# A change to a kernel

A Trainium2 kernel in Tile for eight cores. Each change is traced through the code before it is run; then its result is given, and at the end why.

## The inputs

From the reference program:

~~~python
kernel_name = 'mk_adj_ffn_d1_adj_r2_6ab273'
~~~

The reference program's inputs, by name, type and shape, before any split over the cores:

~~~text
x: bfloat16 [1354, 256]
adj: bfloat16 [1354, 1354]
L0_gnn_Wq: bfloat16 [256, 256]
L0_gnn_bq: bfloat16 [256]
L0_gnn_Wk: bfloat16 [256, 256]
L0_gnn_bk: bfloat16 [256]
L0_gnn_Wv: bfloat16 [256, 256]
L0_gnn_bv: bfloat16 [256]
L0_ffn_router_w: bfloat16 [256, 8]
L0_ffn_w1: bfloat16 [8, 256, 1024]
L0_ffn_b1: bfloat16 [8, 1024]
L0_ffn_w2: bfloat16 [8, 1024, 256]
L0_ffn_b2: bfloat16 [8, 256]
L0_ffn_gamma: bfloat16 [8, 256]
L0_ffn_beta: bfloat16 [8, 256]
~~~

## The kernel

This version passes the check below.

~~~python
import concourse.bass as bass
from concourse import mybir
AF = mybir.ActivationFunctionType
OP = mybir.AluOpType
AX = mybir.AxisListType
BF = mybir.dt.bfloat16
F32 = mybir.dt.float32
U32 = mybir.dt.uint32
ET = mybir.EngineType
N, D, F, E = 1354, 256, 1024, 8
NT = 11
TC = 170
HB = 85
C = 64
def input_shard_spec():
    return {}
def kernel(tc, ins, outs):
    nc = tc.nc
    with tc.sbuf_pool(name="sb", bufs=1) as sb, tc.psum_pool(name="ps", bufs=1) as ps:
        with tc.manual_schedule(engines={ET.PE, ET.DVE, ET.Activation, ET.Pool, ET.SP}):
            res = body(tc, nc, ins, sb, ps)
        gather(tc, nc, sb, res, outs[0])
def gather(tc, nc, sb, res, out):
    every = sb.tile([HB, 8, 2 * D], BF, name="every", tag="every")
    with tc.collective(replica_groups=[list(range(8))], shared_outs=[every[:]], sems=1) as cc:
        (recv,) = cc.sems
        inc = cc.remote_dma_broadcast_einops(every[:], res[:].rearrange("p h d -> p (h d)"), remote_sem=recv,
                                             repeat="R p f -> S p R f")
        cc.wait_inc(recv, inc, acquire=[every[:]])
    nc.sync.dma_start(out=out[:7 * TC, :].rearrange("(r h p) d -> p r h d", h=2, p=HB),
                      in_=every[:, :7, :].rearrange("p r (h d) -> p r h d", h=2))
    dup = 8 * TC - N
    nc.scalar.dma_start(out=out[7 * TC:N - HB, :], in_=every[dup:, 7, :D])
    nc.scalar.dma_start(out=out[N - HB:, :], in_=every[:, 7, D:])
def body(tc, nc, ins, sb, ps):
    V, S, G, T = nc.vector, nc.scalar, nc.gpsimd, nc.tensor
    def st(shape, dt=F32, name=None, bufs=1):
        return sb.tile(shape, dt, name=name, tag=name, bufs=bufs)
    nbuf = {"A": 2, "B": 4, "C": 1, "D": 1}
    def pt(tag, dt=F32):
        w = 512 if dt == F32 else 1024
        return ps.tile([128, w], dt, name="ps_" + tag + ("f" if dt == F32 else "h"), tag=tag, bufs=nbuf[tag])
    x_sb = st([128, NT, D], BF, "x_sb")
    adj = st([HB, 2, NT * 128], BF, "adj")
    xo = st([HB, 2, D], BF, "xo")
    wq = st([128, 2, D], BF, "wq")
    wk = st([128, 2, D], BF, "wk")
    wv = st([128, 2, D], BF, "wv")
    G.memset(x_sb[64:128, NT - 1, :], 0.0)
    G.memset(adj[:, :, N:], -1e30)
    def ldx(a, b):
        nc.sync.dma_start(out=x_sb[:, a:b, :], in_=ins["x"][a * 128:b * 128, :].rearrange("(t p) d -> p t d", p=128))
    ldx(0, 4)
    S.dma_start(out=wk[:], in_=ins["L0_gnn_Wk"].rearrange("(t p) d -> p t d", p=128))
    ldx(4, 8)
    S.dma_start(out=wq[:], in_=ins["L0_gnn_Wq"].rearrange("(t p) d -> p t d", p=128))
    pid = nc.sync.partition_id()
    start = nc.s_assert_within(pid * TC - (pid // 7) * (8 * TC - N), 0, N - TC,
                                skip_runtime_bounds_check_because="pid is in range(8)")
    nc.sync.dma_start(out=xo[:], in_=ins["x"][bass.ds(start, TC), :].rearrange("(h p) d -> p h d", p=HB))
    ldx(8, 10)
    S.preload_act_table_set("natural_log_exp_and_others")
    nc.sync.dma_start(out=x_sb[:N - 1280, 10, :], in_=ins["x"][1280:N, :])
    nc.sync.dma_start(out=adj[:, :, :N], in_=ins["adj"][bass.ds(start, TC), :].rearrange("(h p) j -> p h j", p=HB))
    S.dma_start(out=wv[:], in_=ins["L0_gnn_Wv"].rearrange("(t p) d -> p t d", p=128))
    rows = st([80, 128], BF, "rows")
    S.dma_start(out=rows[0:64, :], in_=ins["L0_ffn_b1"].rearrange("e (t p) -> (e t) p", p=128))
    b1r = st([128, E, 128], BF, "b1r")
    G.memset(b1r[:], 0.0)
    S.dma_start(out=b1r[0:4, :, :], in_=ins["L0_ffn_b1"][:, :F // 2].rearrange("e (t p) -> t e p", p=128))
    w1, w2 = [], []
    for e in range(E):
        w1.append(st([128, 2, F], BF, f"w1_{e}"))
        w2.append(st([128, 8, D], BF, f"w2_{e}"))
        nc.sync.dma_start(out=w1[e][:], in_=ins["L0_ffn_w1"][e].rearrange("(t p) f -> p t f", p=128))
        nc.sync.dma_start(out=w2[e][:], in_=ins["L0_ffn_w2"][e].rearrange("(t p) d -> p t d", p=128))
    ones = st([128, 512], BF, "ones")
    V.memset(ones[:], 1.0)
    epa = st([128, 1], F32, "epa")
    V.memset(epa[:], 1e-5)
    epb = st([128, 1], F32, "epb")
    V.memset(epb[:], 1e-6)
    onf = st([128, 128], F32, "onf")
    V.memset(onf[:], 1.0 / D)
    idf = st([128, 128], F32, "idf")
    G.memset(idf[:], 0.0)
    G.affine_select(out=idf[:], in_=idf[:], compare_op=OP.not_equal, fill=1.0, base=0,
                    pattern=[[-1, 128]], channel_multiplier=1)
    idb = st([128, 128], BF, "idb")
    V.tensor_copy(out=idb[:], in_=idf[:])
    id2 = st([HB, HB], BF, "id2")
    V.tensor_scalar(out=id2[:], in0=idf[:HB, :HB], scalar1=2.0, scalar2=None, op0=OP.mult)
    nid = st([HB, HB], F32, "nid")
    V.tensor_scalar(out=nid[:], in0=idf[:HB, :HB], scalar1=-1.0, scalar2=None, op0=OP.mult)
    bqc = st([128, 2], BF, "bqc")
    G.dma_start(out=bqc[:], in_=ins["L0_gnn_bq"].rearrange("(t p) -> p t", p=128))
    rw = st([128, 2, E], BF, "rw")
    G.dma_start(out=rw[:], in_=ins["L0_ffn_router_w"].rearrange("(t p) e -> p t e", p=128))
    bvc = st([128, 2], BF, "bvc")
    G.dma_start(out=bvc[:], in_=ins["L0_gnn_bv"].rearrange("(t p) -> p t", p=128))
    bv = st([1, D], BF, "bv")
    G.dma_start(out=bv[:], in_=ins["L0_gnn_bv"].rearrange("(o d) -> o d", o=1))
    G.dma_start(out=rows[64:80, :], in_=ins["L0_ffn_b2"].rearrange("e (t p) -> (e t) p", p=128))
    gam = st([E, D], BF, "gam")
    G.dma_start(out=gam[:], in_=ins["L0_ffn_gamma"][:, :])
    bet = st([E, D], BF, "bet")
    G.dma_start(out=bet[:], in_=ins["L0_ffn_beta"][:, :])
    acc = pt("D")
    def W(n, cols=512):
        for _ in range(n):
            T.matmul(out=acc[:, :cols], lhsT=ones[:, :128], rhs=ones[:, :cols], start=True, stop=True,
                     skip_group_check=True)
    def rstd(o, var, eps):
        S.activation(out=o, in_=var, func=AF.Ln, bias=eps)
        S.activation(out=o, in_=o, func=AF.Exp, scale=-0.5)
    class LN:
        def __init__(self, src, n, parts, name):
            self.src, self.n, self.parts = src, n, parts
            self.bs = st([parts, n, 6], F32, name + "_bs")
            self.mv = st([parts, n, 2], F32, name + "_mv")
            self.rs = st([parts, n], F32, name + "_rs")
            self.nm = st([parts, n], F32, name + "_nm")
        def stat(self, *idx):
            for i in idx:
                V.bn_stats(out=self.bs[:, i, :], in_=self.src[:, i, :])
        def aggr(self):
            for i in range(self.n):
                V.bn_aggr(out=self.mv[:, i, :], in_=self.bs[:, i, :])
        def stats(self):
            self.stat(*range(self.n))
            self.aggr()
        def rstd(self):
            rstd(self.rs[:], self.mv[:, :, 1], epa[:self.parts, :])
        def nmr(self):
            G.tensor_tensor(out=self.nm[:], in0=self.mv[:, :, 0], in1=self.rs[:], op=OP.mult)
            G.tensor_scalar(out=self.nm[:], in0=self.nm[:], scalar1=-1.0, scalar2=None, op0=OP.mult)
        def norm(self, eng, out, i):
            if eng == "A":
                S.activation(out=out, in_=self.src[:, i, :], func=AF.Identity, bias=self.nm[:, i:i + 1],
                             scale=self.rs[:, i:i + 1])
            else:
                (V if eng == "V" else G).tensor_scalar(out=out, in0=self.src[:, i, :], scalar1=self.mv[:, i, 0:1],
                                                       scalar2=self.rs[:, i:i + 1], op0=OP.subtract, op1=OP.mult)
    xn = st([128, NT, D], BF, "xn")
    xnT = st([128, 2, NT * 128], BF, "xnT")
    lg0 = LN(x_sb[:, 0:4, :], 4, 128, "ln0")
    lg1 = LN(x_sb[:, 4:8, :], 4, 128, "ln1")
    lg2 = LN(x_sb[:, 8:11, :], 3, 128, "ln2")
    lgo = LN(xo, 2, HB, "lno")
    xno = st([HB, 2, D], BF, "xno")
    xnoT = st([128, 2, TC], BF, "xnoT")
    def norm(lg, a, i, eng):
        lg.norm(eng, xn[:, a + i, :], i)
    def tr(a, n):
        p = pt("A", BF)
        for i in range(n):
            for dt in range(2):
                T.transpose(out=p[:, dt * 512 + i * 128:dt * 512 + (i + 1) * 128],
                            in_=xn[:, a + i, dt * 128:(dt + 1) * 128], identity=idb[:])
        return p
    def ev(p, a, n, eng):
        o = xnT[:, :, a * 128:(a + n) * 128]
        i = p[:].rearrange("p (t j) -> p t j", t=2)[:, :, :n * 128]
        V.tensor_copy(out=o, in_=i) if eng == "V" else S.copy(out=o, in_=i)
    W(8)
    lg0.stats()
    lg1.stat(0, 1)
    lgo.stats()
    gm = st([128, 2, D], BF, "gm")
    pg = pt("C")
    for dt in range(2):
        for ot in range(2):
            T.matmul(out=pg[:, dt * D:(dt + 1) * D], lhsT=wq[:, ot, dt * 128:(dt + 1) * 128], rhs=wk[:, ot, :],
                     start=(ot == 0), stop=(ot == 1))
    W(2)
    lg0.rstd()
    lg0.nmr()
    norm(lg0, 0, 3, "G")
    norm(lg0, 0, 0, "V")
    norm(lg0, 0, 2, "V")
    norm(lg0, 0, 1, "A")
    S.mul(out=gm[:], in_=pg[:].rearrange("p (t d) -> p t d", t=2), mul=1.0 / 16)
    lgo.rstd()
    for h in range(2):
        lgo.norm("V", xno[:, h, :], h)
    lg1.stat(2, 3)
    lg1.aggr()
    p0 = tr(0, 2)
    ev(p0, 0, 2, "A")
    W(1)
    p1 = tr(2, 2)
    ev(p1, 2, 2, "A")
    p = pt("C", BF)
    for h in range(2):
        for dt in range(2):
            T.transpose(out=p[:, dt * 256 + h * 86:dt * 256 + h * 86 + HB],
                        in_=xno[:, h, dt * 128:(dt + 1) * 128], identity=idb[:HB, :HB])
    for h in range(2):
        V.tensor_copy(out=xnoT[:, :, h * HB:(h + 1) * HB],
                      in_=p[:, :512].rearrange("p (t i) -> p t i", t=2)[:, :, h * 86:h * 86 + HB])
    lg1.rstd()
    lg1.nmr()
    W(1)
    ptt = pt("C")
    for dt2 in range(2):
        for dt in range(2):
            T.matmul(out=ptt[:, dt2 * TC:(dt2 + 1) * TC], lhsT=gm[:, dt, dt2 * 128:(dt2 + 1) * 128],
                     rhs=xnoT[:, dt, :], start=(dt == 0), stop=(dt == 1))
    for dt in range(2):
        for ot in range(2):
            T.matmul(out=ptt[:, 2 * TC + dt:2 * TC + dt + 1], lhsT=wk[:, ot, dt * 128:(dt + 1) * 128],
                     rhs=bqc[:, ot:ot + 1], start=(ot == 0), stop=(ot == 1))
    lg2.stat(0, 1)
    norm(lg1, 4, 2, "G")
    norm(lg1, 4, 1, "A")
    kb = st([128, 2], F32, "kb")
    V.tensor_scalar(out=kb[:], in0=ptt[:, 2 * TC:2 * TC + 2], scalar1=1.0 / 16, scalar2=None, op0=OP.mult)
    tT = st([128, 2, TC], BF, "tT")
    V.tensor_scalar(out=tT[:, 0, :], in0=ptt[:, :TC], scalar1=kb[:, 0:1], scalar2=None, op0=OP.add)
    S.activation(out=tT[:, 1, :], in_=ptt[:, TC:2 * TC], func=AF.Identity, bias=kb[:, 1:2])
    norm(lg1, 4, 0, "V")
    lg2.stat(2)
    lg2.aggr()
    norm(lg1, 4, 3, "A")
    lg2.rstd()
    lg2.nmr()
    groups = [(0, 3), (3, 6), (6, 9), (9, 11)]
    sc = []
    mx4 = st([128, 4, TC], F32, "mx4")
    def sadj(b):
        t0, t1 = groups[b]
        p = pt("B")
        sc.append(p)
        for t in range(t0, t1):
            o = (t - t0) * TC
            for h in range(2):
                T.matmul(out=p[:, o + h * HB:o + (h + 1) * HB], lhsT=adj[:, h, t * 128:(t + 1) * 128], rhs=id2[:],
                         start=(t == t0 and h == 0), stop=False)
    def scores(b):
        t0, t1 = groups[b]
        for t in range(t0, t1):
            o = (t - t0) * TC
            for dt in range(2):
                T.matmul(out=sc[b][:, o:o + TC], lhsT=xnT[:, dt, t * 128:(t + 1) * 128], rhs=tT[:, dt, :],
                         start=False, stop=(t == t1 - 1 and dt == 1))
    def smax(b):
        t0, t1 = groups[b]
        V.tensor_reduce(out=mx4[:, b, :], in_=sc[b][:, :(t1 - t0) * TC].rearrange("p (t i) -> p i t", i=TC),
                        axis=AX.X, op=OP.max)
    def mmax(b, eng):
        eng.tensor_tensor(out=mx4[:, 0, :], in0=mx4[:, 0, :], in1=mx4[:, b, :], op=OP.max)
    for b in range(4):
        sadj(b)
    scores(0)
    W(1)
    p2 = tr(4, 2)
    ev(p2, 4, 2, "A")
    norm(lg2, 8, 0, "V")
    norm(lg2, 8, 1, "A")
    norm(lg2, 8, 2, "V")
    smax(0)
    W(1)
    p3 = tr(6, 2)
    ev(p3, 6, 2, "A")
    scores(1)
    p4 = tr(8, 2)
    ev(p4, 8, 2, "A")
    smax(1)
    mmax(1, V)
    p5 = tr(10, 1)
    ev(p5, 10, 1, "A")
    scores(2)
    smax(2)
    mmax(2, V)
    scores(3)
    smax(3)
    mmax(3, V)
    eq = st([128, 4, 128], BF, "eq")
    G.affine_select(out=eq[:], in_=ones[:, :].rearrange("p (q r) -> p q r", q=4), compare_op=OP.is_ge, fill=0.0,
                    base=0, pattern=[[128, 4], [1, 128]], channel_multiplier=-C)
    G.affine_select(out=eq[:], in_=eq[:], compare_op=OP.is_ge, fill=0.0, base=C - 1,
                    pattern=[[-128, 4], [-1, 128]], channel_multiplier=C)
    tri = st([HB, HB], BF, "tri")
    G.affine_select(out=tri[:], in_=ones[:HB, :HB], compare_op=OP.is_ge, fill=0.0, base=0,
                    pattern=[[1, HB]], channel_multiplier=-1)
    ioe = st([HB, E], F32, "ioe")
    G.iota(ioe[:], pattern=[[1, E]], base=0, channel_multiplier=0, allow_small_or_imprecise_dtypes=True)
    iot = st([HB, C, E], BF, "iot")
    G.iota(iot[:], pattern=[[1, C], [0, E]], base=1, channel_multiplier=0, allow_small_or_imprecise_dtypes=True)
    pb = pt("A")
    for h in range(2):
        T.matmul(out=pb[:HB, h * D:(h + 1) * D], lhsT=ones[0:1, :HB], rhs=bv[:], start=(h == 0), stop=False)
        T.matmul(out=pb[:HB, h * D:(h + 1) * D], lhsT=idb[:HB, :HB], rhs=xo[:, h, :], start=False, stop=(h == 1))
    xbv = st([HB, 2, D], F32, "xbv")
    S.copy(out=xbv[:], in_=pb[:HB, :].rearrange("p (h d) -> p h d", h=2))
    pc = pt("C")
    for dt in range(2):
        T.matmul(out=pc[:, 64:64 + E], lhsT=ones[:, :128], rhs=rw[:, dt, :], start=(dt == 0), stop=(dt == 1))
    T.matmul(out=pc[:, 128:208], lhsT=rows[:], rhs=idb[:80, :80], start=True, stop=True)
    rwc = st([128, 2, E], F32, "rwc")
    rwp = st([128, 2, 2, E], BF, "rwp")
    for dt in range(2):
        V.scalar_tensor_tensor(out=rwc[:, dt, :], in0=pc[:, 64:64 + E], scalar=-1.0 / D, in1=rw[:, dt, :],
                               op0=OP.mult, op1=OP.add)
    G.tensor_copy(out=rwp[:, :, 0, :], in_=rwc[:])
    G.tensor_tensor(out=rwp[:, :, 1, :], in0=rwc[:], in1=rwp[:, :, 0, :], op=OP.subtract)
    bcol = st([128, 80], F32, "bcol")
    S.copy(out=bcol[:], in_=pc[:, 128:208])
    pw = pt("A", BF)
    for dt in range(2):
        for ot in range(2):
            T.transpose(out=pw[:, dt * D + ot * 128:dt * D + (ot + 1) * 128],
                        in_=wv[:, ot, dt * 128:(dt + 1) * 128], identity=idb[:])
    for dt in range(2):
        for h in range(2):
            T.transpose(out=pw[:, 512 + dt * 256 + h * 86:512 + dt * 256 + h * 86 + HB],
                        in_=xo[:, h, dt * 128:(dt + 1) * 128], identity=idb[:HB, :HB])
    wvT = st([128, 2, D], BF, "wvT")
    S.copy(out=wvT[:], in_=pw[:, :2 * D].rearrange("p (t d) -> p t d", t=2))
    xoT = st([128, 2, 172], BF, "xoT")
    S.copy(out=xoT[:], in_=pw[:, 512:].rearrange("p (t i) -> p t i", t=2)[:, :, :172])
    pm_ = pt("A")
    for h in range(2):
        T.transpose(out=pm_[:HB, h * 128:(h + 1) * 128], in_=mx4[:, 0, h * HB:(h + 1) * HB], identity=idf[:])
    mx = st([HB, 2], F32, "mx")
    V.tensor_reduce(out=mx[:], in_=pm_[:HB, :256].rearrange("p (h j) -> p h j", h=2), axis=AX.X, op=OP.max)
    nmd = st([HB, 2, HB], BF, "nmd")
    V.tensor_tensor(out=nmd[:], in0=nid[:].unsqueeze(1).to_broadcast([HB, 2, HB]),
                    in1=mx[:].unsqueeze(2).to_broadcast([HB, 2, HB]), op=OP.mult)
    for dt in range(2):
        for ot in range(2):
            for k in range(2):
                T.matmul(out=pc[:, 16 + dt * E:16 + (dt + 1) * E], lhsT=wv[:, ot, dt * 128:(dt + 1) * 128],
                         rhs=rwp[:, ot, k, :], start=(ot == 0 and k == 0), stop=(ot == 1 and k == 1),
                         skip_group_check=True)
    for h in range(2):
        for dt in range(2):
            for k in range(2):
                o = pc[:HB, 32 + h * E:32 + (h + 1) * E]
                T.matmul(out=o, lhsT=xoT[:, dt, h * 86:h * 86 + HB], rhs=rwp[:, dt, k, :],
                         start=(dt == 0 and k == 0), stop=False, skip_group_check=True)
                T.matmul(out=o, lhsT=bvc[:, dt:dt + 1].to_broadcast([128, HB]), rhs=rwp[:, dt, k, :],
                         start=False, stop=(dt == 1 and k == 1), skip_group_check=True)
    wvr = st([128, 2, 2, E], BF, "wvr")
    wvp = pc[:, 16:32].rearrange("p (t e) -> p t e", t=2)
    V.tensor_copy(out=wvr[:, :, 0, :], in_=wvp)
    V.tensor_tensor(out=wvr[:, :, 1, :], in0=wvp, in1=wvr[:, :, 0, :], op=OP.subtract)
    xr = st([HB, 2, E], F32, "xr")
    V.tensor_copy(out=xr[:], in_=pc[:HB, 32:48].rearrange("p (h e) -> p h e", h=2))
    W(2)
    P = st([128, NT, TC], BF, "P")
    for b, (t0, t1) in enumerate(groups):
        n = t1 - t0
        T.matmul(out=sc[b][:, :n * TC], lhsT=ones[:HB, :128],
                 rhs=nmd[:].rearrange("p h i -> p (h i)").unsqueeze(1).to_broadcast([HB, n, TC]),
                 start=False, stop=True, skip_group_check=True)
        S.activation(out=P[:, t0:t1, :], in_=sc[b][:, :n * TC].rearrange("p (t i) -> p t i", i=TC), func=AF.Exp)
    pu = pt("A")
    def rowsum(b):
        for t in range(*groups[b]):
            for h in range(2):
                T.matmul(out=pc[:HB, h:h + 1], lhsT=P[:, t, h * HB:(h + 1) * HB], rhs=ones[:, 0:1],
                         start=(t == 0 and h == 0), stop=(t == NT - 1 and h == 1), skip_group_check=True)
    def uacc(b):
        for t in range(*groups[b]):
            for dt in range(2):
                T.matmul(out=pu[:, dt * TC:(dt + 1) * TC], lhsT=xn[:, t, dt * 128:(dt + 1) * 128], rhs=P[:, t, :],
                         start=(t == 0 and dt == 0), stop=(t == NT - 1 and dt == 1))
    W(1)
    uacc(0)
    rowsum(0)
    uacc(1)
    rowsum(1)
    uacc(2)
    rowsum(2)
    uacc(3)
    uT = st([128, 2, TC], BF, "uT")
    V.tensor_copy(out=uT[:, 0, :], in_=pu[:, :TC])
    S.copy(out=uT[:, 1, :], in_=pu[:, TC:2 * TC])
    rowsum(3)
    rinv = st([HB, 2], F32, "rinv")
    V.reciprocal(out=rinv[:], in_=pc[:HB, 0:2])
    for h in range(2):
        for dt in range(2):
            for k in range(2):
                T.matmul(out=pc[:HB, 48 + h * E:48 + (h + 1) * E], lhsT=uT[:, dt, h * HB:(h + 1) * HB],
                         rhs=wvr[:, dt, k, :], start=(dt == 0 and k == 0), stop=(dt == 1 and k == 1),
                         skip_group_check=True)
    pa = pt("A")
    for h in range(2):
        for dt in range(2):
            T.matmul(out=pa[:HB, h * D:(h + 1) * D], lhsT=uT[:, dt, h * HB:(h + 1) * HB], rhs=wvT[:, dt, :],
                     start=(dt == 0), stop=(dt == 1))
    gamb = st([128, 4, D], BF, "gamb")
    for q2 in range(2):
        p = pt("B")
        for k in range(2):
            T.matmul(out=p[:, k * D:(k + 1) * D], lhsT=eq[:E, 2 * q2 + k, :], rhs=gam[:], start=True, stop=True)
        S.copy(out=gamb[:, 2 * q2:2 * q2 + 2, :], in_=p[:].rearrange("p (t d) -> p t d", t=2))
    W(5)
    x1 = st([HB, 2, D], F32, "x1")
    lx = LN(x1, 2, HB, "lx")
    lgt = st([HB, 2, E], F32, "lgt")
    for h in range(2):
        V.scalar_tensor_tensor(out=lgt[:, h, :], in0=pc[:HB, 48 + h * E:48 + (h + 1) * E], scalar=rinv[:, h:h + 1],
                               in1=xr[:, h, :], op0=OP.mult, op1=OP.add)
    for h in range(2):
        V.scalar_tensor_tensor(out=x1[:, h, :], in0=pa[:HB, h * D:(h + 1) * D], scalar=rinv[:, h:h + 1],
                               in1=xbv[:, h, :], op0=OP.mult, op1=OP.add)
    lx.stats()
    v8 = st([HB, 2, 8], F32, "v8")
    i8 = st([HB, 2, 8], U32, "i8")
    for h in range(2):
        V.max(out=v8[:, h, :], in_=lgt[:, h, :])
    for h in range(2):
        V.max_index(out=i8[:, h, :], in_max=v8[:, h, :], in_values=lgt[:, h, :])
    lx.rstd()
    lx.nmr()
    xf = st([HB, 2, D], BF, "xf")
    lx.norm("A", xf[:, 0, :], 0)
    lx.norm("A", xf[:, 1, :], 1)
    mk = st([HB, 2, 2, E], BF, "mk")
    V.tensor_tensor(out=mk[:], in0=ioe[:].unsqueeze(1).unsqueeze(1).to_broadcast([HB, 2, 2, E]),
                    in1=i8[:, :, 0:2].rearrange("p h k -> p k h").unsqueeze(3).to_broadcast([HB, 2, 2, E]),
                    op=OP.is_equal)
    ms = st([HB, 2, E], BF, "ms")
    V.tensor_tensor(out=ms[:], in0=mk[:, 0], in1=mk[:, 1], op=OP.add)
    pp = pt("A")
    T.matmul(out=pp[:HB, 0:E], lhsT=tri[:], rhs=ms[:, 0, :], start=True, stop=True)
    T.matmul(out=pp[:HB, E:2 * E], lhsT=tri[:], rhs=ms[:, 1, :], start=True, stop=False)
    T.matmul(out=pp[:HB, E:2 * E], lhsT=ones[:HB, :HB], rhs=ms[:, 0, :], start=False, stop=True)
    pm = st([HB, 2, E], BF, "pm")
    V.tensor_tensor(out=pm[:], in0=pp[:HB, :2 * E].rearrange("p (h e) -> p h e", h=2), in1=ms[:], op=OP.mult)
    sel = st([HB, 2, C, E], BF, "sel")
    for h in range(2):
        V.tensor_tensor(out=sel[:, h], in0=iot[:], in1=pm[:, h, :].unsqueeze(1).to_broadcast([HB, C, E]),
                        op=OP.is_equal)
    W(3)
    xs = st([128, 2, E, C], BF, "xs")
    for dt in range(2):
        p = pt("B")
        for h in range(2):
            T.matmul(out=p[:], lhsT=xf[:, h, dt * 128:(dt + 1) * 128], rhs=sel[:, h].rearrange("p c e -> p (c e)"),
                     start=(h == 0), stop=(h == 1))
        i = p[:].rearrange("p (c e) -> p e c", e=E)
        if dt == 0:
            V.tensor_copy(out=xs[:, dt], in_=i)
        else:
            S.copy(out=xs[:, dt], in_=i)
    xsb = st([128, 2, E, C], BF, "xsb")
    for dt in range(2):
        G.tensor_tensor(out=xsb[:, dt], in0=xs[:, dt],
                        in1=bcol[:, 64:80].rearrange("p (e t) -> p t e", t=2)[:, dt, :].unsqueeze(2).to_broadcast([128, E, C]),
                        op=OP.add)
    dl = st([HB, 2], F32, "dl")
    V.tensor_tensor(out=dl[:], in0=v8[:, :, 1], in1=v8[:, :, 0], op=OP.subtract)
    V.tensor_tensor(out=dl[:], in0=dl[:], in1=lx.rs[:], op=OP.mult)
    g2 = st([HB, 2, 2], F32, "g2")
    ex = st([HB, 2], F32, "ex")
    S.activation(out=ex[:], in_=dl[:], func=AF.Exp)
    V.tensor_scalar(out=dl[:], in0=ex[:], scalar1=1.0, scalar2=None, op0=OP.add)
    V.reciprocal(out=g2[:, 0, :], in_=dl[:])
    V.tensor_tensor(out=g2[:, 1, :], in0=ex[:], in1=g2[:, 0, :], op=OP.mult)
    wm = st([HB, 2, 2, E], F32, "wm")
    G.tensor_tensor(out=wm[:], in0=mk[:], in1=g2[:].unsqueeze(3).to_broadcast([HB, 2, 2, E]), op=OP.mult)
    wt = st([HB, 2, E], BF, "wt")
    G.tensor_tensor(out=wt[:], in0=wm[:, 0], in1=wm[:, 1], op=OP.add)
    ws = st([HB, 2, E, C], BF, "ws")
    for h in range(2):
        G.tensor_tensor(out=ws[:, h], in0=sel[:, h].rearrange("p c e -> p e c"),
                        in1=wt[:, h, :].unsqueeze(2).to_broadcast([HB, E, C]), op=OP.mult)
    hTs, pzs, zts = {}, {}, {}
    def Hst(e):
        hT = hTs[e] = st([128, 8, C], BF, "hT", bufs=3)
        p = pt("B")
        T.matmul(out=p[:, :4 * C], lhsT=b1r[:, e, :], rhs=eq[:, 0:2, :].rearrange("p q r -> p (q r)"),
                 start=True, stop=False)
        for ft in (4, 5, 6, 7, 0, 1, 2, 3):
            for dt in range(2):
                T.matmul(out=p[:, ft * C:(ft + 1) * C], lhsT=w1[e][:, dt, ft * 128:(ft + 1) * 128],
                         rhs=xs[:, dt, e, :], start=False, stop=(ft == 3 and dt == 1))
        i = p[:].rearrange("p (t c) -> p t c", c=C)
        for ft in range(4, 8):
            S.activation(out=hT[:, ft, :], in_=i[:, ft, :], func=AF.Relu, bias=bcol[:, e * 8 + ft:e * 8 + ft + 1])
        V.tensor_scalar(out=hT[:, 0:4, :], in0=i[:, 0:4, :], scalar1=0.0, scalar2=None, op0=OP.max)
    def Zst(e):
        q, e2 = divmod(e, 2)
        if e2 == 0:
            pzs[q] = pt("A")
        pz, hT = pzs[q], hTs[e]
        for ft in range(8):
            for dt in range(2):
                o = dt * 128 + e2 * C
                T.matmul(out=pz[:, o:o + C], lhsT=w2[e][:, ft, dt * 128:(dt + 1) * 128], rhs=hT[:, ft, :],
                         start=(e2 == 0 and ft == 0 and dt == 0), stop=(e2 == 1 and dt == 1 and ft == 7))
        if e2 == 1:
            zT = zts[q] = st([128, 2, 2, C], BF, "zT", bufs=2)
            V.tensor_tensor(out=zT[:], in0=pz[:, :256].rearrange("p (t e c) -> p t e c", t=2, e=2),
                            in1=xsb[:, :, e - 1:e + 1, :], op=OP.add)
    zgs = {}
    def Tst(q):
        z = pt("C")
        zT = zts[q]
        for dt in range(2):
            T.matmul(out=z[:, dt * 128:(dt + 1) * 128], lhsT=zT[:, dt].rearrange("p e c -> p (e c)"), rhs=idb[:], start=True, stop=True)
        for h in range(2):
            T.matmul(out=z[:, 256 + h * HB:256 + (h + 1) * HB],
                     lhsT=ws[:, h, 2 * q:2 * q + 2, :].rearrange("p e c -> p (e c)"), rhs=idb[:HB, :HB],
                     start=True, stop=True)
        bs = st([128, 6], F32, "zbs", bufs=2)
        mv = st([128, 2], F32, "zmv", bufs=2)
        rs = st([128, 1], F32, "zrs", bufs=2)
        V.bn_stats(out=bs[:], in_=z[:, :D])
        V.bn_aggr(out=mv[:], in_=bs[:])
        rstd(rs[:], mv[:, 1:2], epb[:])
        zg = st([128, D], BF, "zg", bufs=2)
        V.scalar_tensor_tensor(out=zg[:], in0=z[:, :D], scalar=mv[:, 0:1], in1=gamb[:, q, :],
                               op0=OP.subtract, op1=OP.mult)
        wsT = st([128, TC], BF, "wsT", bufs=2)
        S.activation(out=wsT[:], in_=z[:, 256:256 + TC], func=AF.Copy, scale=rs[:])
        zgs[q] = zg, wsT
    def ACC(q):
        zg, wsT = zgs[q]
        for h in range(2):
            T.matmul(out=acc[:HB, h * D:(h + 1) * D], lhsT=wsT[:, h * HB:(h + 1) * HB], rhs=zg[:],
                     start=False, stop=(q == 3), skip_group_check=True)
    W(1)
    Hst(0)
    for h in range(2):
        T.matmul(out=acc[:HB, h * D:(h + 1) * D], lhsT=idf[:HB, :HB], rhs=x1[:, h, :],
                 start=(h == 0), stop=False, skip_group_check=True)
    Hst(1)
    Zst(0)
    p = pt("C")
    for h in range(2):
        T.matmul(out=p[:E, h * HB:(h + 1) * HB], lhsT=wt[:, h, :], rhs=idb[:HB, :HB], start=True, stop=True)
    wtT = st([E, TC], BF, "wtT")
    S.copy(out=wtT[:], in_=p[:E, :TC])
    Hst(2)
    Zst(1)
    for h in range(2):
        T.matmul(out=acc[:HB, h * D:(h + 1) * D], lhsT=wtT[:, h * HB:(h + 1) * HB], rhs=bet[:],
                 start=False, stop=False, skip_group_check=True)
    Hst(3)
    Zst(2)
    Tst(0)
    Hst(4)
    Zst(3)
    ACC(0)
    Hst(5)
    Zst(4)
    Tst(1)
    Hst(6)
    Zst(5)
    ACC(1)
    Hst(7)
    Zst(6)
    Tst(2)
    Zst(7)
    ACC(2)
    Tst(3)
    ACC(3)
    res = st([HB, 2, D], BF, "res")
    V.tensor_copy(out=res[:, 0, :], in_=acc[:HB, :D])
    S.copy(out=res[:, 1, :], in_=acc[:HB, D:])
    return res
~~~

## The check

Each version is built for the chip and then run in the instruction-level simulator with its race detector on. The run must end, and the outputs must be finite and agree with the reference within bounds. A version can fail by a data race, a semaphore race, a deadlock, NaN or inf, wrong values, a read of memory that it has not written, or a refusal by the build. The simulator fills memory that was never written with NaN and refuses most reads of bytes that still belong to an earlier tile. Tile gives a tile its slot at its first write; tiles of one tag take their slots in the order in which the code first writes them, while other ready work may be reordered; a deadlock over slots is found when the kernel is built.

## Change 1, to the kernel above

~~~diff
--- before.py
+++ after.py
@@ -46,7 +46,13 @@
     wq = st([128, 2, D], BF, "wq")
     wk = st([128, 2, D], BF, "wk")
     wv = st([128, 2, D], BF, "wv")
-    G.memset(x_sb[64:128, NT - 1, :], 0.0)
+    ones = st([128, 512], BF, "ones")
+    V.memset(ones[:], 1.0)
+    V.memset(x_sb[64:128, NT - 1, :], 0.0)
+    idf = st([128, 128], F32, "idf")
+    G.memset(idf[:], 0.0)
+    G.affine_select(out=idf[:], in_=idf[:], compare_op=OP.not_equal, fill=1.0, base=0,
+                    pattern=[[-1, 128]], channel_multiplier=1)
     G.memset(adj[:, :, N:], -1e30)
     def ldx(a, b):
         nc.sync.dma_start(out=x_sb[:, a:b, :], in_=ins["x"][a * 128:b * 128, :].rearrange("(t p) d -> p t d", p=128))
@@ -58,34 +64,25 @@
     start = nc.s_assert_within(pid * TC - (pid // 7) * (8 * TC - N), 0, N - TC,
                                 skip_runtime_bounds_check_because="pid is in range(8)")
     nc.sync.dma_start(out=xo[:], in_=ins["x"][bass.ds(start, TC), :].rearrange("(h p) d -> p h d", p=HB))
+    rw = st([128, 2, E], BF, "rw")
+    S.dma_start(out=rw[:], in_=ins["L0_ffn_router_w"].rearrange("(t p) e -> p t e", p=128))
     ldx(8, 10)
     S.preload_act_table_set("natural_log_exp_and_others")
     nc.sync.dma_start(out=x_sb[:N - 1280, 10, :], in_=ins["x"][1280:N, :])
     nc.sync.dma_start(out=adj[:, :, :N], in_=ins["adj"][bass.ds(start, TC), :].rearrange("(h p) j -> p h j", p=HB))
     S.dma_start(out=wv[:], in_=ins["L0_gnn_Wv"].rearrange("(t p) d -> p t d", p=128))
-    rows = st([80, 128], BF, "rows")
-    S.dma_start(out=rows[0:64, :], in_=ins["L0_ffn_b1"].rearrange("e (t p) -> (e t) p", p=128))
-    b1r = st([128, E, 128], BF, "b1r")
-    G.memset(b1r[:], 0.0)
-    S.dma_start(out=b1r[0:4, :, :], in_=ins["L0_ffn_b1"][:, :F // 2].rearrange("e (t p) -> t e p", p=128))
+    rows = st([64, 128], BF, "rows")
+    S.dma_start(out=rows[:], in_=ins["L0_ffn_b1"].rearrange("e (t p) -> (e t) p", p=128))
     w1, w2 = [], []
     for e in range(E):
         w1.append(st([128, 2, F], BF, f"w1_{e}"))
         w2.append(st([128, 8, D], BF, f"w2_{e}"))
         nc.sync.dma_start(out=w1[e][:], in_=ins["L0_ffn_w1"][e].rearrange("(t p) f -> p t f", p=128))
         nc.sync.dma_start(out=w2[e][:], in_=ins["L0_ffn_w2"][e].rearrange("(t p) d -> p t d", p=128))
-    ones = st([128, 512], BF, "ones")
-    V.memset(ones[:], 1.0)
     epa = st([128, 1], F32, "epa")
     V.memset(epa[:], 1e-5)
     epb = st([128, 1], F32, "epb")
     V.memset(epb[:], 1e-6)
-    onf = st([128, 128], F32, "onf")
-    V.memset(onf[:], 1.0 / D)
-    idf = st([128, 128], F32, "idf")
-    G.memset(idf[:], 0.0)
-    G.affine_select(out=idf[:], in_=idf[:], compare_op=OP.not_equal, fill=1.0, base=0,
-                    pattern=[[-1, 128]], channel_multiplier=1)
     idb = st([128, 128], BF, "idb")
     V.tensor_copy(out=idb[:], in_=idf[:])
     id2 = st([HB, HB], BF, "id2")
@@ -94,21 +91,15 @@
     V.tensor_scalar(out=nid[:], in0=idf[:HB, :HB], scalar1=-1.0, scalar2=None, op0=OP.mult)
     bqc = st([128, 2], BF, "bqc")
     G.dma_start(out=bqc[:], in_=ins["L0_gnn_bq"].rearrange("(t p) -> p t", p=128))
-    rw = st([128, 2, E], BF, "rw")
-    G.dma_start(out=rw[:], in_=ins["L0_ffn_router_w"].rearrange("(t p) e -> p t e", p=128))
     bvc = st([128, 2], BF, "bvc")
     G.dma_start(out=bvc[:], in_=ins["L0_gnn_bv"].rearrange("(t p) -> p t", p=128))
     bv = st([1, D], BF, "bv")
     G.dma_start(out=bv[:], in_=ins["L0_gnn_bv"].rearrange("(o d) -> o d", o=1))
-    G.dma_start(out=rows[64:80, :], in_=ins["L0_ffn_b2"].rearrange("e (t p) -> (e t) p", p=128))
-    gam = st([E, D], BF, "gam")
-    G.dma_start(out=gam[:], in_=ins["L0_ffn_gamma"][:, :])
-    bet = st([E, D], BF, "bet")
-    G.dma_start(out=bet[:], in_=ins["L0_ffn_beta"][:, :])
     acc = pt("D")
+    wb = [acc]
     def W(n, cols=512):
         for _ in range(n):
-            T.matmul(out=acc[:, :cols], lhsT=ones[:, :128], rhs=ones[:, :cols], start=True, stop=True,
+            T.matmul(out=wb[0][:, :cols], lhsT=ones[:, :128], rhs=ones[:, :cols], start=True, stop=True,
                      skip_group_check=True)
     def rstd(o, var, eps):
         S.activation(out=o, in_=var, func=AF.Ln, bias=eps)
@@ -172,24 +163,40 @@
         for ot in range(2):
             T.matmul(out=pg[:, dt * D:(dt + 1) * D], lhsT=wq[:, ot, dt * 128:(dt + 1) * 128], rhs=wk[:, ot, :],
                      start=(ot == 0), stop=(ot == 1))
-    W(2)
+    pc = pt("B")
+    for dt in range(2):
+        T.matmul(out=pc[:, 0:E], lhsT=ones[:, :128], rhs=rw[:, dt, :], start=(dt == 0), stop=(dt == 1))
+    T.matmul(out=pc[:, 64:128], lhsT=rows[:], rhs=idb[:64, :64], start=True, stop=True)
+    for dt in range(2):
+        for ot in range(2):
+            T.matmul(out=pc[:, 16 + dt:17 + dt], lhsT=wk[:, ot, dt * 128:(dt + 1) * 128],
+                     rhs=bqc[:, ot:ot + 1], start=(ot == 0), stop=(ot == 1))
+    W(5)
     lg0.rstd()
     lg0.nmr()
     norm(lg0, 0, 3, "G")
     norm(lg0, 0, 0, "V")
     norm(lg0, 0, 2, "V")
+    S.mul(out=gm[:], in_=pg[:].rearrange("p (t d) -> p t d", t=2), mul=1.0 / 16)
     norm(lg0, 0, 1, "A")
-    S.mul(out=gm[:], in_=pg[:].rearrange("p (t d) -> p t d", t=2), mul=1.0 / 16)
     lgo.rstd()
+    lg1.stat(2, 3)
     for h in range(2):
         lgo.norm("V", xno[:, h, :], h)
-    lg1.stat(2, 3)
     lg1.aggr()
+    rwc = st([128, 2, E], F32, "rwc")
+    rwp = st([128, 2, 2, E], BF, "rwp")
+    for dt in range(2):
+        V.scalar_tensor_tensor(out=rwc[:, dt, :], in0=pc[:, 0:E], scalar=-1.0 / D, in1=rw[:, dt, :],
+                               op0=OP.mult, op1=OP.add)
+    kb = st([128, 2], F32, "kb")
+    V.tensor_scalar(out=kb[:], in0=pc[:, 16:18], scalar1=1.0 / 16, scalar2=None, op0=OP.mult)
     p0 = tr(0, 2)
     ev(p0, 0, 2, "A")
-    W(1)
+    W(1, 256)
     p1 = tr(2, 2)
     ev(p1, 2, 2, "A")
+    W(1)
     p = pt("C", BF)
     for h in range(2):
         for dt in range(2):
@@ -200,30 +207,33 @@
                       in_=p[:, :512].rearrange("p (t i) -> p t i", t=2)[:, :, h * 86:h * 86 + HB])
     lg1.rstd()
     lg1.nmr()
-    W(1)
-    ptt = pt("C")
+    W(2)
+    tT = st([128, 2, TC], BF, "tT")
+    ptt = [pt("C"), pt("B")]
     for dt2 in range(2):
         for dt in range(2):
-            T.matmul(out=ptt[:, dt2 * TC:(dt2 + 1) * TC], lhsT=gm[:, dt, dt2 * 128:(dt2 + 1) * 128],
+            T.matmul(out=ptt[dt2][:, :TC], lhsT=gm[:, dt, dt2 * 128:(dt2 + 1) * 128],
                      rhs=xnoT[:, dt, :], start=(dt == 0), stop=(dt == 1))
-    for dt in range(2):
-        for ot in range(2):
-            T.matmul(out=ptt[:, 2 * TC + dt:2 * TC + dt + 1], lhsT=wk[:, ot, dt * 128:(dt + 1) * 128],
-                     rhs=bqc[:, ot:ot + 1], start=(ot == 0), stop=(ot == 1))
+    norm(lg1, 4, 2, "G")
     lg2.stat(0, 1)
-    norm(lg1, 4, 2, "G")
     norm(lg1, 4, 1, "A")
-    kb = st([128, 2], F32, "kb")
-    V.tensor_scalar(out=kb[:], in0=ptt[:, 2 * TC:2 * TC + 2], scalar1=1.0 / 16, scalar2=None, op0=OP.mult)
-    tT = st([128, 2, TC], BF, "tT")
-    V.tensor_scalar(out=tT[:, 0, :], in0=ptt[:, :TC], scalar1=kb[:, 0:1], scalar2=None, op0=OP.add)
-    S.activation(out=tT[:, 1, :], in_=ptt[:, TC:2 * TC], func=AF.Identity, bias=kb[:, 1:2])
+    V.tensor_scalar(out=tT[:, 0, :], in0=ptt[0][:, :TC], scalar1=kb[:, 0:1], scalar2=None, op0=OP.add)
+    S.activation(out=tT[:, 1, :], in_=ptt[1][:, :TC], func=AF.Identity, bias=kb[:, 1:2])
     norm(lg1, 4, 0, "V")
     lg2.stat(2)
     lg2.aggr()
     norm(lg1, 4, 3, "A")
     lg2.rstd()
     lg2.nmr()
+    b1r = st([128, E, 128], BF, "b1r")
+    G.memset(b1r[:], 0.0)
+    G.dma_start(out=b1r[0:4, :, :], in_=ins["L0_ffn_b1"][:, :F // 2].rearrange("e (t p) -> t e p", p=128))
+    gam = st([E, D], BF, "gam")
+    G.dma_start(out=gam[:], in_=ins["L0_ffn_gamma"][:, :])
+    rows2 = st([16, 128], BF, "rows2")
+    G.dma_start(out=rows2[:], in_=ins["L0_ffn_b2"].rearrange("e (t p) -> (e t) p", p=128))
+    bet = st([E, D], BF, "bet")
+    G.dma_start(out=bet[:], in_=ins["L0_ffn_beta"][:, :])
     groups = [(0, 3), (3, 6), (6, 9), (9, 11)]
     sc = []
     mx4 = st([128, 4, TC], F32, "mx4")
@@ -251,13 +261,13 @@
         eng.tensor_tensor(out=mx4[:, 0, :], in0=mx4[:, 0, :], in1=mx4[:, b, :], op=OP.max)
     for b in range(4):
         sadj(b)
+    W(1)
     scores(0)
-    W(1)
     p2 = tr(4, 2)
     ev(p2, 4, 2, "A")
     norm(lg2, 8, 0, "V")
+    norm(lg2, 8, 2, "V")
     norm(lg2, 8, 1, "A")
-    norm(lg2, 8, 2, "V")
     smax(0)
     W(1)
     p3 = tr(6, 2)
@@ -287,25 +297,10 @@
     G.iota(ioe[:], pattern=[[1, E]], base=0, channel_multiplier=0, allow_small_or_imprecise_dtypes=True)
     iot = st([HB, C, E], BF, "iot")
     G.iota(iot[:], pattern=[[1, C], [0, E]], base=1, channel_multiplier=0, allow_small_or_imprecise_dtypes=True)
-    pb = pt("A")
-    for h in range(2):
-        T.matmul(out=pb[:HB, h * D:(h + 1) * D], lhsT=ones[0:1, :HB], rhs=bv[:], start=(h == 0), stop=False)
-        T.matmul(out=pb[:HB, h * D:(h + 1) * D], lhsT=idb[:HB, :HB], rhs=xo[:, h, :], start=False, stop=(h == 1))
-    xbv = st([HB, 2, D], F32, "xbv")
-    S.copy(out=xbv[:], in_=pb[:HB, :].rearrange("p (h d) -> p h d", h=2))
-    pc = pt("C")
-    for dt in range(2):
-        T.matmul(out=pc[:, 64:64 + E], lhsT=ones[:, :128], rhs=rw[:, dt, :], start=(dt == 0), stop=(dt == 1))
-    T.matmul(out=pc[:, 128:208], lhsT=rows[:], rhs=idb[:80, :80], start=True, stop=True)
-    rwc = st([128, 2, E], F32, "rwc")
-    rwp = st([128, 2, 2, E], BF, "rwp")
-    for dt in range(2):
-        V.scalar_tensor_tensor(out=rwc[:, dt, :], in0=pc[:, 64:64 + E], scalar=-1.0 / D, in1=rw[:, dt, :],
-                               op0=OP.mult, op1=OP.add)
     G.tensor_copy(out=rwp[:, :, 0, :], in_=rwc[:])
     G.tensor_tensor(out=rwp[:, :, 1, :], in0=rwc[:], in1=rwp[:, :, 0, :], op=OP.subtract)
-    bcol = st([128, 80], F32, "bcol")
-    S.copy(out=bcol[:], in_=pc[:, 128:208])
+    bcol = st([128, 64], F32, "bcol")
+    S.copy(out=bcol[:], in_=pc[:, 64:128])
     pw = pt("A", BF)
     for dt in range(2):
         for ot in range(2):
@@ -315,11 +310,19 @@
         for h in range(2):
             T.transpose(out=pw[:, 512 + dt * 256 + h * 86:512 + dt * 256 + h * 86 + HB],
                         in_=xo[:, h, dt * 128:(dt + 1) * 128], identity=idb[:HB, :HB])
+    xoT = st([128, 2, 172], BF, "xoT")
+    S.copy(out=xoT[:], in_=pw[:, 512:].rearrange("p (t i) -> p t i", t=2)[:, :, :172])
     wvT = st([128, 2, D], BF, "wvT")
     S.copy(out=wvT[:], in_=pw[:, :2 * D].rearrange("p (t d) -> p t d", t=2))
-    xoT = st([128, 2, 172], BF, "xoT")
-    S.copy(out=xoT[:], in_=pw[:, 512:].rearrange("p (t i) -> p t i", t=2)[:, :, :172])
-    pm_ = pt("A")
+    pv = pt("A")
+    for dt in range(2):
+        for ot in range(2):
+            for k in range(2):
+                T.matmul(out=pv[:, dt * E:(dt + 1) * E], lhsT=wv[:, ot, dt * 128:(dt + 1) * 128],
+                         rhs=rwp[:, ot, k, :], start=(ot == 0 and k == 0), stop=(ot == 1 and k == 1),
+                         skip_group_check=True)
+    W(3)
+    pm_ = pt("C")
     for h in range(2):
         T.transpose(out=pm_[:HB, h * 128:(h + 1) * 128], in_=mx4[:, 0, h * HB:(h + 1) * HB], identity=idf[:])
     mx = st([HB, 2], F32, "mx")
@@ -327,27 +330,11 @@
     nmd = st([HB, 2, HB], BF, "nmd")
     V.tensor_tensor(out=nmd[:], in0=nid[:].unsqueeze(1).to_broadcast([HB, 2, HB]),
                     in1=mx[:].unsqueeze(2).to_broadcast([HB, 2, HB]), op=OP.mult)
-    for dt in range(2):
-        for ot in range(2):
-            for k in range(2):
-                T.matmul(out=pc[:, 16 + dt * E:16 + (dt + 1) * E], lhsT=wv[:, ot, dt * 128:(dt + 1) * 128],
-                         rhs=rwp[:, ot, k, :], start=(ot == 0 and k == 0), stop=(ot == 1 and k == 1),
-                         skip_group_check=True)
-    for h in range(2):
-        for dt in range(2):
-            for k in range(2):
-                o = pc[:HB, 32 + h * E:32 + (h + 1) * E]
-                T.matmul(out=o, lhsT=xoT[:, dt, h * 86:h * 86 + HB], rhs=rwp[:, dt, k, :],
-                         start=(dt == 0 and k == 0), stop=False, skip_group_check=True)
-                T.matmul(out=o, lhsT=bvc[:, dt:dt + 1].to_broadcast([128, HB]), rhs=rwp[:, dt, k, :],
-                         start=False, stop=(dt == 1 and k == 1), skip_group_check=True)
+    W(3)
     wvr = st([128, 2, 2, E], BF, "wvr")
-    wvp = pc[:, 16:32].rearrange("p (t e) -> p t e", t=2)
+    wvp = pv[:, :2 * E].rearrange("p (t e) -> p t e", t=2)
     V.tensor_copy(out=wvr[:, :, 0, :], in_=wvp)
     V.tensor_tensor(out=wvr[:, :, 1, :], in0=wvp, in1=wvr[:, :, 0, :], op=OP.subtract)
-    xr = st([HB, 2, E], F32, "xr")
-    V.tensor_copy(out=xr[:], in_=pc[:HB, 32:48].rearrange("p (h e) -> p h e", h=2))
-    W(2)
     P = st([128, NT, TC], BF, "P")
     for b, (t0, t1) in enumerate(groups):
         n = t1 - t0
@@ -355,87 +342,90 @@
                  rhs=nmd[:].rearrange("p h i -> p (h i)").unsqueeze(1).to_broadcast([HB, n, TC]),
                  start=False, stop=True, skip_group_check=True)
         S.activation(out=P[:, t0:t1, :], in_=sc[b][:, :n * TC].rearrange("p (t i) -> p t i", i=TC), func=AF.Exp)
-    pu = pt("A")
-    def rowsum(b):
-        for t in range(*groups[b]):
-            for h in range(2):
-                T.matmul(out=pc[:HB, h:h + 1], lhsT=P[:, t, h * HB:(h + 1) * HB], rhs=ones[:, 0:1],
-                         start=(t == 0 and h == 0), stop=(t == NT - 1 and h == 1), skip_group_check=True)
+    for h in range(2):
+        T.matmul(out=acc[:HB, h * D:(h + 1) * D], lhsT=ones[0:1, :HB], rhs=bv[:], start=(h == 0), stop=False,
+                 skip_group_check=True)
+        T.matmul(out=acc[:HB, h * D:(h + 1) * D], lhsT=idb[:HB, :HB], rhs=xo[:, h, :], start=False, stop=False,
+                 skip_group_check=True)
+    pu = [pt("A"), pt("A")]
+    prs = pt("C")
     def uacc(b):
         for t in range(*groups[b]):
             for dt in range(2):
-                T.matmul(out=pu[:, dt * TC:(dt + 1) * TC], lhsT=xn[:, t, dt * 128:(dt + 1) * 128], rhs=P[:, t, :],
-                         start=(t == 0 and dt == 0), stop=(t == NT - 1 and dt == 1))
-    W(1)
+                T.matmul(out=pu[dt][:, :TC], lhsT=xn[:, t, dt * 128:(dt + 1) * 128], rhs=P[:, t, :],
+                         start=(t == 0), stop=(t == NT - 1))
+            T.matmul(out=prs[:, :TC], lhsT=ones[:, :128], rhs=P[:, t, :], start=(t == 0), stop=(t == NT - 1))
     uacc(0)
-    rowsum(0)
-    uacc(1)
-    rowsum(1)
-    uacc(2)
-    rowsum(2)
-    uacc(3)
-    uT = st([128, 2, TC], BF, "uT")
-    V.tensor_copy(out=uT[:, 0, :], in_=pu[:, :TC])
-    S.copy(out=uT[:, 1, :], in_=pu[:, TC:2 * TC])
-    rowsum(3)
-    rinv = st([HB, 2], F32, "rinv")
-    V.reciprocal(out=rinv[:], in_=pc[:HB, 0:2])
+    pl = pt("B")
     for h in range(2):
         for dt in range(2):
             for k in range(2):
-                T.matmul(out=pc[:HB, 48 + h * E:48 + (h + 1) * E], lhsT=uT[:, dt, h * HB:(h + 1) * HB],
-                         rhs=wvr[:, dt, k, :], start=(dt == 0 and k == 0), stop=(dt == 1 and k == 1),
-                         skip_group_check=True)
-    pa = pt("A")
+                o = pl[:HB, h * E:(h + 1) * E]
+                T.matmul(out=o, lhsT=xoT[:, dt, h * 86:h * 86 + HB], rhs=rwp[:, dt, k, :],
+                         start=(h == 0 and dt == 0 and k == 0), stop=False, skip_group_check=True)
+                T.matmul(out=o, lhsT=bvc[:, dt:dt + 1].to_broadcast([128, HB]), rhs=rwp[:, dt, k, :],
+                         start=False, stop=False, skip_group_check=True)
+    uacc(1)
+    uacc(2)
+    uacc(3)
+    wb[0] = pt("B")
+    uT = st([128, 2, TC], BF, "uT")
+    rsi = st([128, TC], F32, "rsi")
+    V.reciprocal(out=rsi[:], in_=prs[:, :TC])
+    for dt in range(2):
+        V.tensor_tensor(out=uT[:, dt, :], in0=pu[dt][:, :TC], in1=rsi[:], op=OP.mult)
+    W(2)
     for h in range(2):
         for dt in range(2):
-            T.matmul(out=pa[:HB, h * D:(h + 1) * D], lhsT=uT[:, dt, h * HB:(h + 1) * HB], rhs=wvT[:, dt, :],
-                     start=(dt == 0), stop=(dt == 1))
+            for k in range(2):
+                T.matmul(out=pl[:HB, h * E:(h + 1) * E], lhsT=uT[:, dt, h * HB:(h + 1) * HB],
+                         rhs=wvr[:, dt, k, :], start=False, stop=(dt == 1 and k == 1 and h == 1), skip_group_check=True)
+    for h in range(2):
+        for dt in range(2):
+            T.matmul(out=acc[:HB, h * D:(h + 1) * D], lhsT=uT[:, dt, h * HB:(h + 1) * HB], rhs=wvT[:, dt, :],
+                     start=False, stop=(dt == 1), skip_group_check=True)
+    x1 = acc[:HB, :].rearrange("p (h d) -> p h d", h=2)
     gamb = st([128, 4, D], BF, "gamb")
     for q2 in range(2):
         p = pt("B")
         for k in range(2):
             T.matmul(out=p[:, k * D:(k + 1) * D], lhsT=eq[:E, 2 * q2 + k, :], rhs=gam[:], start=True, stop=True)
         S.copy(out=gamb[:, 2 * q2:2 * q2 + 2, :], in_=p[:].rearrange("p (t d) -> p t d", t=2))
-    W(5)
-    x1 = st([HB, 2, D], F32, "x1")
     lx = LN(x1, 2, HB, "lx")
-    lgt = st([HB, 2, E], F32, "lgt")
-    for h in range(2):
-        V.scalar_tensor_tensor(out=lgt[:, h, :], in0=pc[:HB, 48 + h * E:48 + (h + 1) * E], scalar=rinv[:, h:h + 1],
-                               in1=xr[:, h, :], op0=OP.mult, op1=OP.add)
-    for h in range(2):
-        V.scalar_tensor_tensor(out=x1[:, h, :], in0=pa[:HB, h * D:(h + 1) * D], scalar=rinv[:, h:h + 1],
-                               in1=xbv[:, h, :], op0=OP.mult, op1=OP.add)
-    lx.stats()
     v8 = st([HB, 2, 8], F32, "v8")
     i8 = st([HB, 2, 8], U32, "i8")
     for h in range(2):
-        V.max(out=v8[:, h, :], in_=lgt[:, h, :])
-    for h in range(2):
-        V.max_index(out=i8[:, h, :], in_max=v8[:, h, :], in_values=lgt[:, h, :])
-    lx.rstd()
-    lx.nmr()
-    xf = st([HB, 2, D], BF, "xf")
-    lx.norm("A", xf[:, 0, :], 0)
-    lx.norm("A", xf[:, 1, :], 1)
+        V.max(out=v8[:, h, :], in_=pl[:HB, h * E:(h + 1) * E])
+    for h in range(2):
+        V.max_index(out=i8[:, h, :], in_max=v8[:, h, :], in_values=pl[:HB, h * E:(h + 1) * E])
     mk = st([HB, 2, 2, E], BF, "mk")
     V.tensor_tensor(out=mk[:], in0=ioe[:].unsqueeze(1).unsqueeze(1).to_broadcast([HB, 2, 2, E]),
                     in1=i8[:, :, 0:2].rearrange("p h k -> p k h").unsqueeze(3).to_broadcast([HB, 2, 2, E]),
                     op=OP.is_equal)
     ms = st([HB, 2, E], BF, "ms")
     V.tensor_tensor(out=ms[:], in0=mk[:, 0], in1=mk[:, 1], op=OP.add)
+    lx.stats()
+    W(2)
     pp = pt("A")
     T.matmul(out=pp[:HB, 0:E], lhsT=tri[:], rhs=ms[:, 0, :], start=True, stop=True)
     T.matmul(out=pp[:HB, E:2 * E], lhsT=tri[:], rhs=ms[:, 1, :], start=True, stop=False)
     T.matmul(out=pp[:HB, E:2 * E], lhsT=ones[:HB, :HB], rhs=ms[:, 0, :], start=False, stop=True)
+    W(3)
+    lx.rstd()
+    lx.nmr()
+    xf = st([HB, 2, D], BF, "xf")
+    lx.norm("A", xf[:, 0, :], 0)
+    lx.norm("A", xf[:, 1, :], 1)
+    p2c = pt("C")
+    T.matmul(out=p2c[:, :16], lhsT=rows2[:], rhs=idb[:16, :16], start=True, stop=True)
+    b2c = st([128, 16], F32, "b2c")
+    S.copy(out=b2c[:], in_=p2c[:, :16])
     pm = st([HB, 2, E], BF, "pm")
     V.tensor_tensor(out=pm[:], in0=pp[:HB, :2 * E].rearrange("p (h e) -> p h e", h=2), in1=ms[:], op=OP.mult)
     sel = st([HB, 2, C, E], BF, "sel")
     for h in range(2):
         V.tensor_tensor(out=sel[:, h], in0=iot[:], in1=pm[:, h, :].unsqueeze(1).to_broadcast([HB, C, E]),
                         op=OP.is_equal)
-    W(3)
     xs = st([128, 2, E, C], BF, "xs")
     for dt in range(2):
         p = pt("B")
@@ -450,7 +440,7 @@
     xsb = st([128, 2, E, C], BF, "xsb")
     for dt in range(2):
         G.tensor_tensor(out=xsb[:, dt], in0=xs[:, dt],
-                        in1=bcol[:, 64:80].rearrange("p (e t) -> p t e", t=2)[:, dt, :].unsqueeze(2).to_broadcast([128, E, C]),
+                        in1=b2c[:].rearrange("p (e t) -> p t e", t=2)[:, dt, :].unsqueeze(2).to_broadcast([128, E, C]),
                         op=OP.add)
     dl = st([HB, 2], F32, "dl")
     V.tensor_tensor(out=dl[:], in0=v8[:, :, 1], in1=v8[:, :, 0], op=OP.subtract)
@@ -472,17 +462,22 @@
     hTs, pzs, zts = {}, {}, {}
     def Hst(e):
         hT = hTs[e] = st([128, 8, C], BF, "hT", bufs=3)
-        p = pt("B")
-        T.matmul(out=p[:, :4 * C], lhsT=b1r[:, e, :], rhs=eq[:, 0:2, :].rearrange("p q r -> p (q r)"),
+        pa, pb = pt("B"), pt("B")
+        for ft in range(4, 8):
+            for dt in range(2):
+                T.matmul(out=pa[:, (ft - 4) * C:(ft - 3) * C], lhsT=w1[e][:, dt, ft * 128:(ft + 1) * 128],
+                         rhs=xs[:, dt, e, :], start=(ft == 4 and dt == 0), stop=(ft == 7 and dt == 1))
+        T.matmul(out=pb[:, :4 * C], lhsT=b1r[:, e, :], rhs=eq[:, 0:2, :].rearrange("p q r -> p (q r)"),
                  start=True, stop=False)
-        for ft in (4, 5, 6, 7, 0, 1, 2, 3):
+        for ft in range(4):
             for dt in range(2):
-                T.matmul(out=p[:, ft * C:(ft + 1) * C], lhsT=w1[e][:, dt, ft * 128:(ft + 1) * 128],
+                T.matmul(out=pb[:, ft * C:(ft + 1) * C], lhsT=w1[e][:, dt, ft * 128:(ft + 1) * 128],
                          rhs=xs[:, dt, e, :], start=False, stop=(ft == 3 and dt == 1))
-        i = p[:].rearrange("p (t c) -> p t c", c=C)
         for ft in range(4, 8):
-            S.activation(out=hT[:, ft, :], in_=i[:, ft, :], func=AF.Relu, bias=bcol[:, e * 8 + ft:e * 8 + ft + 1])
-        V.tensor_scalar(out=hT[:, 0:4, :], in0=i[:, 0:4, :], scalar1=0.0, scalar2=None, op0=OP.max)
+            S.activation(out=hT[:, ft, :], in_=pa[:, (ft - 4) * C:(ft - 3) * C], func=AF.Relu,
+                         bias=bcol[:, e * 8 + ft:e * 8 + ft + 1])
+        V.tensor_scalar(out=hT[:, 0:4, :], in0=pb[:, :4 * C].rearrange("p (t c) -> p t c", c=C),
+                        scalar1=0.0, scalar2=None, op0=OP.max)
     def Zst(e):
         q, e2 = divmod(e, 2)
         if e2 == 0:
@@ -526,9 +521,6 @@
                      start=False, stop=(q == 3), skip_group_check=True)
     W(1)
     Hst(0)
-    for h in range(2):
-        T.matmul(out=acc[:HB, h * D:(h + 1) * D], lhsT=idf[:HB, :HB], rhs=x1[:, h, :],
-                 start=(h == 0), stop=False, skip_group_check=True)
     Hst(1)
     Zst(0)
     p = pt("C")
~~~

### Trace

1. Hunks in order.
 - `ones`, `idf` and the `x_sb` tail memset move up; the memset goes from Pool to Vector.
 - `rw` is loaded on the Scalar queue; `rows` shrinks to [64,128]; `onf` goes.
 - `b1r`, `gam`, `bet` and a new `rows2` load later, from Pool.
 - `W` writes `wb[0]`, at first `acc`.
 - `pc` moves from late tag C to early tag B; `kb` and `rwc` read it early.
 - `ptt` becomes two tiles, tags C and B.
 - `pb`/`xbv` go. `pv` (A), `pm_` (C), `pu` (two of A), `prs` (C), `pl` (B) and `wb[0]` (B) are new or moved.
 - `x1` becomes a view of `acc`; `rinv`, `xr` and `lgt` go; `p2c`/`b2c` (C) are new.
 - `Hst` takes two B tiles per expert.

2. Early moves. `V.memset(x_sb[64:128, NT - 1, :], 0.0)` is still before the DMA of `x_sb[:N - 1280, 10, :]`, 74 rows. Rows 64 to 73 overlap, and both accesses are to one tile, so Tile's access history orders them. `idf` is complete on Pool before Vector copies it to `idb`. These close.

3. `pc` contents. Columns 0:8 come from `rw`, 64:128 from `rows` (64 partitions against `idb[:64, :64]`), and 16 and 17 from `wk`/`bqc`. Each group is finished before the next one starts, so a `start` clearing the bank's bits hurts nothing: the Trainium skill's PSUM page says that bits are cleared, not data. The values are sound.

4. Who reads `pc`, and when? Vector reads 0:8 for `rwc` and 16:18 for `kb`, both before `p0 = tr(0, 2)`. The third reader is `S.copy(out=bcol[:], in_=pc[:, 64:128])`. That line is unmoved: it stands after the two `iota` calls, hence after `ev(p5, 10, 1, "A")` and `smax(3)`. The slot of `pc` cannot be released before that copy on the Scalar engine.

5. Tag B holds `"B": 4`. First writes in code order are `pc`, `ptt[1]`, then `sc[0]`, `sc[1]`, `sc[2]`, `sc[3]`.
 - `pc` takes the first slot and `ptt[1]` the second.
 - `ptt[1]` has its last read at `S.activation(out=tT[:, 1, :], in_=ptt[1][:, :TC], ...)`, before the score section, so its slot returns.
 - `sc[0]` and `sc[1]` take the third and fourth slots, and `sc[2]` can take the one `ptt[1]` gave back.
 - `sc[3]` needs a fifth place: `pc` is unread by `bcol`, and `sc[0..2]` are live until their `AF.Exp` reads, much later.

6. What does `sc[3]` wait for, then? The loop `for b in range(4): sadj(b)` issues all four first writes on the Tensor engine in a row. `sadj(3)` runs t = 9, 10, four matmuls into `sc[3]`, and the first needs the slot. The earliest candidate for release is `pc`, so it waits for the `bcol` copy.

7. Can the `bcol` copy run while the Tensor engine stands at `sadj(3)`? The body is under `tc.manual_schedule(engines={ET.PE, ET.DVE, ET.Activation, ET.Pool, ET.SP})`, which names every engine; read as its name says, each keeps the code order. On Scalar, between the `tT` activation and the `bcol` copy stand `ev(p2, 4, 2, "A")`, `ev(p3, ...)`, `ev(p4, ...)` and `ev(p5, ...)`. `ev(p2)` reads `p2 = tr(4, 2)`, transposes that follow `sadj(3)`, `W(1)` and `scores(0)` on the Tensor engine.

8. The cycle follows: `sadj(3)` waits for the slot of `pc`; that waits for the `bcol` copy; that stands behind `ev(p2)` on Scalar; `ev(p2)` waits for `tr(4, 2)`; that stands behind `sadj(3)` on the Tensor engine. Strict FIFO on ScalarE, as the Trainium skill's TensorE page states, gives the chip no escape once this order is emitted. One escape would be a builder that hoists the `bcol` copy, whose inputs are indeed ready early. The manual schedule line speaks against that.

9. The earlier form did not have this: `pc` was tag C and was first written after `smax(3)`, so tag B carried just the four score tiles there. The growth to five live tiles comes from this change.

10. Other slots. For A, `pw` is read out by the `xoT` and `wvT` copies and `pv` by `wvr`, both in front of the matmuls filling `pu[0]` and `pu[1]`; no cycle. For C, `pm_` is read by `mx` before `prs`, `prs` by `rsi` before `p2c`. For later B tiles, `pl` and `wb[0]` stay live through the router section, leaving two slots to rotate for `gamb` and `xs`; the `Hst` pair fits once they are released.

11. `acc` as `x1`. Could a filler matmul wipe it? After the first `bv` matmul with `start=(h == 0)` no `W` runs until `wb[0] = pt("B")`, so fillers go to another bank. Half h=1 has no start, but its bits were cleared by the h=0 start over the bank, so its first write overwrites. Vector and Scalar reads of the partial sum are synchronised, and later matmuls add beta and the expert terms. This is right.

12. `pl`: one start clears the bank, the second half overwrites and then accumulates; `uT` is already multiplied by `rsi`, and `prs` with a ones stationary holds the row sum on all 128 partitions. `V.tensor_tensor` there takes one PSUM and one SBUF input, which is legal. `b2c` is written before `xsb` reads it. `rows2`, `gam`, `bet` and `b1r` are all loaded before their first reads in code order.

13. Weighing: arithmetic, bank use and accumulation flags hold. The slot cycle of steps 5 to 8 does not depend on timing under code order per engine, and it would be met at build time. The forecast is a deadlock over tag B at `sadj(3)`, with the reordering of the `bcol` copy as the remaining doubt.

Verdict before the run: it deadlocks (chance of passing: 10 in 100).

### Result

The version deadlocked.

~~~text
concourse.bass_interp.DeadlockException: Deadlock detected!
Tile ps_Bf_349 (needed by I-350, InstMatmult from kernel.py::247) is waiting for a slot of tag 'B' of pool 'ps' (bufs=4); all of that tag's slots are held by ps_Bf_230, ps_Bf_328, ps_Bf_335, ps_Bf_342.
If the tiles on a line above must be live at the same time, raise bufs= for their tag or give some of them another tag.
Core 0, ins I-351, InstMatmult from kernel.py::247 deadlocked waiting for instruction I-350, InstMatmult from kernel.py::247 to start in instruction I-351
Core 0, ins I-352, InstMatmult from kernel.py::247 deadlocked waiting for instruction I-350, InstMatmult from kernel.py::247 to start in instruction I-352
Core 0, ins I-354, InstMatmult from kernel.py::102 deadlocked waiting for instruction I-353, InstMatmult from kernel.py::247 to start in instruction I-354
Core 0, ins I-355, InstMatmult from kernel.py::254 deadlocked waiting for instruction I-354, InstMatmult from kernel.py::102 to start in instruction I-355
Core 0, ins I-356, InstMatmult from kernel.py::254 deadlocked waiting for instruction I-355, InstMatmult from kernel.py::254 to start in instruction I-356
Core 0, ins I-357, InstMatmult from kernel.py::254 deadlocked waiting for instruction I-356, InstMatmult from kernels/tile_own_a
~~~

## Trying a fix

Steps 5 to 8 found it: ps_Bf_349 is `sc[3]`; ps_Bf_328, ps_Bf_335 and ps_Bf_342 are `sc[0]` to `sc[2]`; ps_Bf_230 is `pc`. The repair must put the `bcol` read before the first score tiles on Scalar; beside `kb`, all of `pc` has been computed.

~~~diff
--- before.py
+++ after.py
@@ -192,4 +192,6 @@
     kb = st([128, 2], F32, "kb")
     V.tensor_scalar(out=kb[:], in0=pc[:, 16:18], scalar1=1.0 / 16, scalar2=None, op0=OP.mult)
+    bcol = st([128, 64], F32, "bcol")
+    S.copy(out=bcol[:], in_=pc[:, 64:128])
     p0 = tr(0, 2)
     ev(p0, 0, 2, "A")
@@ -300,6 +302,4 @@
     G.tensor_copy(out=rwp[:, :, 0, :], in_=rwc[:])
     G.tensor_tensor(out=rwp[:, :, 1, :], in0=rwc[:], in1=rwp[:, :, 0, :], op=OP.subtract)
-    bcol = st([128, 64], F32, "bcol")
-    S.copy(out=bcol[:], in_=pc[:, 64:128])
     pw = pt("A", BF)
     for dt in range(2):
~~~

The moved copy stands before `ev(p0, 0, 2, "A")` on Scalar, so `pc` frees its slot and four score tiles fit tag B. SBUF use is unchanged. Later B tiles count four with `pl`, `wb[0]` and two rotating; the last `W(1)` releases `wb[0]` before the `Hst` pairs need all four. The remaining risk is a fault in the accumulation into `acc` or `pl` that the deadlock hid, which looks small. Chance of passing: 87 in 100.

The patched version passed the check.

The run confirms that the earlier `bcol` copy breaks the cycle and that nothing later fails the check; the patched version was not run on a chip. It cures the fault and keeps all of the change, but puts the copy ahead of `ev(p0, 0, 2, "A")` on Scalar. "The repair must put the `bcol` read before the first score tiles" is too strict: any place before `ev(p2, 4, 2, "A")` breaks the cycle, even one after the `sadj` loop, since nothing on Scalar ahead of that line waits for `sadj(3)`.

## Why change 1 failed

The deciding rule, from the message and the code: a tile holds its slot until its last reader and its last write are done, and `manual_schedule` keeps each engine that it names in code order. Before the change the late copy was safe because `pc` was tag `C`, first written after `smax(3)`, and tag `B` carried just the score tiles there.

On a chip. The build stops while the instructions are being ordered, so no program exists and nothing reaches a chip.

The trace in hindsight. The forecast was right, and steps 5 to 8 decided it. Two details are off, and neither bears on the verdict. Step 1 says that the `x_sb` tail memset moves up, but it stays in its place and only changes engine, with the `ones` memset now ahead of it. Step 10 leaves two slots of tag B for `xs`, but the last read of `pl` is `V.max_index`, and `sel`, which the `xs` matmuls read, depends on its result, so `pl` is no longer held there and `wb[0]` still is. The result settles the doubt left in step 8: the builder did not hoist the ready `bcol` copy past the earlier Scalar work. Steps 10 to 12, on the other slots, `acc` and `pl`, concern lines that the patched version keeps; it passed the check with them.

To carry over. When a PSUM tile moves to a busier tag and an earlier place, find its last reader in each engine's code order, and count it as live through every first write of that tag before that reader. If the reader stands behind work that waits for a write for which the full tag has no free slot, even if only through another engine's code order, and no other slot of the tag can come free for that write, the tag deadlocks.
